# A change to a kernel

A Trainium2 kernel in Tile for eight cores. Each change is traced through the code before it is run; then its result is given, and at the end why.

## The inputs

From the reference program:

~~~python
kernel_name = 'mk_seq_postln_d1_jaxref_r8_38d937'
~~~

The reference program's inputs, by name, type and shape, before any split over the cores:

~~~text
L0_attn_u: bfloat16 [4, 1024, 128]
L0_attn_W_in: bfloat16 [256, 128]
L0_attn_log_lambda: bfloat16 [256]
L0_attn_W_out: bfloat16 [128, 256]
L0_attn_D: bfloat16 [128]
L0_ffn_ln1_w: bfloat16 [128]
L0_ffn_ln2_w: bfloat16 [128]
L0_ffn_Wq: bfloat16 [128, 128]
L0_ffn_bq: bfloat16 [128]
L0_ffn_Wk: bfloat16 [128, 32]
L0_ffn_bk: bfloat16 [32]
L0_ffn_Wv: bfloat16 [128, 32]
L0_ffn_bv: bfloat16 [32]
L0_ffn_qn_w: bfloat16 [8]
L0_ffn_kn_w: bfloat16 [8]
L0_ffn_Wg: bfloat16 [8, 8]
L0_ffn_bg: bfloat16 [8]
L0_ffn_Wo: bfloat16 [128, 128]
L0_ffn_bo: bfloat16 [128]
L0_ffn_Wr: bfloat16 [128, 8]
L0_ffn_br: bfloat16 [8]
L0_ffn_W1: bfloat16 [8, 128, 512]
L0_ffn_b1: bfloat16 [8, 512]
L0_ffn_W2: bfloat16 [8, 256, 128]
L0_ffn_b2: bfloat16 [8, 128]
~~~

## The kernel

This version passes the check below.

~~~python
import numpy as np
import ml_dtypes
import concourse.bass as bass
from concourse import mybir
BF = mybir.dt.bfloat16
F32 = mybir.dt.float32
I32 = mybir.dt.int32
ACTF = mybir.ActivationFunctionType
ALU = mybir.AluOpType
P = 128
NEG = -1.0e30
def input_shard_spec():
    return {"L0_attn_u": (("core_a", "core_b"), None, None)}
def _tables():
    inv_freq = 1.0 / 10000.0 ** (np.arange(0, 8, 2, dtype=np.float64) / 8.0)
    rope = np.zeros((2, P, 4, 2, 3, 8), np.float32)
    p = np.arange(P)
    for par in range(2):
        for c in range(4):
            toks = [128 * (2 * c + p // 64) + 64 * par + p % 64]
            for b in range(2):
                half = np.where(p < 64, par, 1 - par)
                toks.append(128 * (2 * c + b) + 64 * half + p % 64)
            for h in range(3):
                f = toks[h][:, None] * inv_freq[None, :]
                rope[par, :, c, 0, h, :] = np.concatenate([np.cos(f), np.cos(f)], 1)
                rope[par, :, c, 1, h, :] = np.concatenate([-np.sin(f), np.sin(f)], 1)
    kmask = np.zeros((2, P, 1), np.float32)
    kmask[0, 64:] = 1.0
    bdmask = (p[:, None] // 8 == p[None, :] // 8).astype(np.float32)
    rep = (np.arange(8)[:, None] == p[None, :] % 8).astype(np.float32)
    return rope, kmask, bdmask, rep
def kernel(tc, ins, outs):
    nc = tc.nc
    bf = ml_dtypes.bfloat16
    rope_np, kmask_np, bd_np, rep_np = _tables()
    rk_np = np.concatenate([rope_np.reshape(2, P, 192), kmask_np], 2)
    rope_d = nc.inline_tensor(rk_np.astype(bf), "rope_c")
    bd_d = nc.inline_tensor(bd_np.astype(bf), "bd_c")
    rep_d = nc.inline_tensor(rep_np.astype(bf), "rep_c")
    u, W_in, ll, W_out, D = (ins["L0_attn_" + n] for n in ("u", "W_in", "log_lambda", "W_out", "D"))
    (ln1_w, ln2_w, Wq, bq, Wk, bk, Wv, bv, qn_w, kn_w, Wg, bg, Wo, bo, Wr, br, W1, b1, W2, b2) = (
        ins["L0_ffn_" + n]
        for n in "ln1_w ln2_w Wq bq Wk bk Wv bv qn_w kn_w Wg bg Wo bo Wr br W1 b1 W2 b2".split()
    )
    out = outs[0]
    V, S, G, T = nc.vector, nc.scalar, nc.gpsimd, nc.tensor
    def col(ap):
        return ap[:].unsqueeze(1)
    def row(ap, n=P):
        return ap[:].partition_broadcast(n)
    with (
        tc.sbuf_pool(name="const", bufs=1) as cp,
        tc.sbuf_pool(name="work", bufs=2) as wp,
        tc.sbuf_pool(name="pt", bufs=4) as pp,
        tc.psum_pool(name="ps_s", bufs=2) as ps_s,
        tc.psum_pool(name="ps_a", bufs=1) as ps_a,
        tc.psum_pool(name="ps_m", bufs=3) as ps_m,
    ):
        def mm(o, l, r, start=True, stop=True, **k):
            return T.matmul(o, l, r, start=start, stop=stop, skip_group_check=True, **k)
        def psm(shape, dt=F32):
            return ps_m.tile(shape, dt, name="psm", tag="psm")
        def ct(shape, dt, name):
            return cp.tile(shape, dt, name=name)
        u_nat = ct([P, 8, P], BF, "u_nat")
        uv = u[0].rearrange("(b p) d -> p b d", p=P)
        win_nat = ct([P, 2, P], BF, "win_nat")
        wout_nat = ct([P, P, 2], BF, "wout_nat")
        llt = ct([P, 2], BF, "llt")
        Dt = ct([P, 1], BF, "Dt")
        l1 = ct([P, 2], BF, "l1")
        wqkv_n = ct([P, 192], BF, "wqkv_n")
        bqkv = ct([P, 192], BF, "bqkv")
        wqk = ct([P, 2, 8], BF, "wqk")
        rk = ct([P, 193], BF, "rk")
        sm8 = ct([8, 12], BF, "sm8")
        eyeb = ct([P, P], BF, "eyeb")
        eye = ct([P, P], F32, "eye")
        onec = ct([P, 1], BF, "onec")
        epsc = ct([P, 3], F32, "epsc")
        qpd = ct([P, 4, 4, 128], BF, "qpd")
        kpd = ct([P, 8, 128], BF, "kpd")
        vaug = ct([P, 8, 4, 9], BF, "vaug")
        lam = ct([P, 2], F32, "lam")
        oml = ct([P, 2], F32, "oml")
        el = ct([P, 2], F32, "el")
        winT = ct([P, 256], BF, "winT")
        uT = ct([P, 4, 2, 2, 64], BF, "uT")
        xs = [ct([P, 4, 2, 2, 64], BF, f"xs{h}") for h in range(2)]
        KT = ct([P, 8, 4, P], BF, "KT")
        Q4 = ct([P, 4, 4, P], BF, "Q4")
        x1b = ct([P, 4, P], F32, "x1b")
        x1s = ct([P, 4, P], F32, "x1s")
        rope = ct([P, 4, 2, 24, 8], BF, "rope")
        w8 = ct([P, 8], F32, "w8")
        woc = ct([P, 2, P], BF, "woc")
        wot = ct([P, 2, P], F32, "wot")
        wom = ct([P, 2], F32, "wom")
        Df = ct([P, 2], F32, "Df")
        dc = ct([P, P], BF, "dc")
        l1f = ct([P, 2], F32, "l1f")
        wqkv = ct([P, 192], BF, "wqkv")
        rep = ct([8, P], BF, "rep")
        bdm = ct([P, P], BF, "bdm")
        bo_b = ct([P, P], BF, "bo_b")
        wo_n = ct([P, P], BF, "wo_n")
        wr_n = ct([P, 8], BF, "wr_n")
        br_b = ct([P, 8], BF, "br_b")
        w1 = ct([P, 8, 512], BF, "w1")
        w2 = ct([P, 8, 2, P], BF, "w2")
        b1p = ct([16, 512], BF, "b1p")
        b2p = ct([16, P], BF, "b2p")
        one1 = ct([P, 1], F32, "one1")
        wgr = ct([8, 16, 8], BF, "wgr")
        wgbd = ct([P, P], BF, "wgbd")
        bgn = ct([P, 1], F32, "bgn")
        wrf = ct([P, 8], F32, "wrf")
        gather = [ct([P, 8, P], BF, f"gather{c}") for c in range(4)]
        mine = [ct([P, P], BF, f"mine{c}") for c in range(4)]
        rkv = rk[:, 0:192].rearrange("p (c t h d) -> p c t h d", c=4, t=2, h=3)
        kpv = kpd[:].rearrange("p b (g r) -> p b g r", g=4)
        qpv = qpd[:].rearrange("p c j (g r) -> p c (j g) r", g=4)
        spar = nc.gpsimd.partition_id() % 2
        tpar = nc.tensor.partition_id() % 2
        tpar = nc.tensor.snap(tpar)
        toth = nc.tensor.snap(1 - tpar)
        def half(t, c, sel):
            return t[:, c, :, bass.ds(sel, 1), :]
        def loads():
            D_ = nc.sync.dma_start
            D_(out=u_nat[:, 0:2, :], in_=uv[:, 0:2, :])
            nc.scalar.dma_start(out=llt[:], in_=ll[:].rearrange("(p h) -> p h", h=2))
            nc.scalar.dma_start(out=win_nat[:], in_=W_in[:, :].rearrange("(p h) d -> p h d", h=2))
            S.preload_act_table_set("natural_log_exp_and_others")
            D_(out=wout_nat[:], in_=W_out[:, :].rearrange("d (p h) -> d p h", h=2))
            nc.gpsimd.dma_start(out=Dt[:], in_=col(D))
            nc.gpsimd.dma_start(out=l1[:, 0:1], in_=col(ln1_w))
            nc.gpsimd.dma_start(
                out=rk[:], in_=rope_d[bass.ds(spar, 1), :, :].rearrange("o p a -> (o p) a"),
            )
            nc.gpsimd.dma_start(out=wqk[:, 0, :], in_=row(qn_w))
            nc.gpsimd.dma_start(out=wqk[:, 1, :], in_=row(kn_w))
            D_(out=u_nat[:, 2:4, :], in_=uv[:, 2:4, :])
            D_(out=wqkv_n[:, 0:128], in_=Wq[:, :])
            D_(out=wqkv_n[:, 128:160], in_=Wk[:, :])
            D_(out=wqkv_n[:, 160:192], in_=Wv[:, :])
            D_(out=u_nat[:, 4:6, :], in_=uv[:, 4:6, :])
            D_(out=bqkv[:, 0:128], in_=row(bq))
            D_(out=bqkv[:, 128:160], in_=row(bk))
            D_(out=bqkv[:, 160:192], in_=row(bv))
            D_(out=u_nat[:, 6:8, :], in_=uv[:, 6:8, :])
            D_(out=sm8[:, 2:3], in_=col(bg))
            D_(out=sm8[:, 3:11], in_=Wg[:, :])
            D_(out=rep[:], in_=rep_d[:, :])
            D_(out=bdm[:], in_=bd_d[:, :])
            D_(out=l1[:, 1:2], in_=col(ln2_w))
            D_(out=bo_b[:], in_=row(bo))
            D_(out=wo_n[:], in_=Wo[:, :])
            D_(out=wr_n[:], in_=Wr[:, :])
            D_(out=br_b[:], in_=row(br))
            D_(out=w1[:], in_=W1[:, :, :].rearrange("e d f -> d e f"))
            D_(out=w2[:], in_=W2[:, :, :].rearrange("e (h f) d -> f e h d", h=2))
            D_(out=b1p[0:8, :], in_=b1[:, :])
            D_(out=b2p[8:16, :], in_=b2[:, :])
        def expand_rope(c):
            for t in range(2):
                wr_ = wp.tile([P, 1, 8], F32, name="wr_")
                G.tensor_tensor(wr_[:, 0, :], rkv[:, c, t, 0, :], w8[:], ALU.mult)
                G.tensor_copy(rope[:, c, t, 0:16, :], wr_[:].to_broadcast([P, 16, 8]))
            for t in range(2):
                G.tensor_copy(
                    rope[:, c, t, 16:24, :].rearrange("p (b g) d -> p b g d", b=2),
                    rkv[:, c, t, 1:3, :].unsqueeze(2).to_broadcast([P, 2, 4, 8]),
                )
        heads = {}
        def head_in(c):
            hd = heads[c] = ps_s.tile([P, 2, 512], F32, name="hd", tag="sps")
            pt = hd[:, 0, :].bitcast(BF)
            for b in range(2):
                T.transpose(pt[:, 128 * b : 128 * b + 128], u_nat[:, 2 * c + b, :], eyeb[:])
            S.activation(uT[:, c].rearrange("p a b c -> p (a b c)"), pt[:, 0:256], ACTF.Copy)
        def head_proj(c):
            up = heads[c][:, 1, :].rearrange("p (h t) -> p h t", h=2)
            for h in range(2):
                mm(up[:, h, :], winT[:, 128 * h : 128 * h + 128], uT[:, c].rearrange("p a b c -> p (a b c)"))
        def scan(c, h):
            up = heads[c][:, 1, :].rearrange("p (h t) -> p h t", h=2)
            init = 0.0 if c == 0 else xs[h][:, c - 1, 1, 1, 63:64]
            V.tensor_tensor_scan(
                xs[h][:, c].rearrange("p a b c -> p (a b c)"),
                lam[:, h : h + 1].to_broadcast([P, 256]),
                up[:, h, :], init, ALU.mult, ALU.add,
            )
        def prep(c):
            zc = psm([P, 512])
            zcv = zc[:, 0:256].rearrange("p (b s i) -> p b s i", b=2, s=2)
            sels = ((0, tpar), (1, toth))
            for s_, sel in sels:
                mm(zcv[:, :, s_, :], dc[:], half(uT, c, sel), start=(s_ == 0), stop=False)
                mm(zcv[:, :, s_, :], eyeb[:], half(uT, c, sel), start=False, stop=False)
            for h in range(2):
                for s_, sel in sels:
                    mm(zcv[:, :, s_, :], woc[:, h, :], half(xs[h], c, sel), start=False, stop=(h == 1))
            yield
            z32 = wp.tile([P, 2, 2, 64], F32, name="z32")
            zv = z32[:].rearrange("p a b c -> p (a b c)")
            S.activation(zv, zc[:, 0:256], ACTF.Copy)
            yield
            zof = wp.tile([P, 2, 64], F32, name="zof")
            zcb = wp.tile([P, 3, 2, 64], BF, name="zcb")
            zcv2 = zcb[:].rearrange("p k b i -> p k (b i)")
            zsq = wp.tile([P, 3, 2, 64], BF, name="zsq")
            zsv = zsq[:].rearrange("p k b i -> p k (b i)")
            S.activation(zsq[:, 0:2].rearrange("p k b i -> p (k b i)"), zv, ACTF.Square)
            V.tensor_copy(zcb[:, 0:2].rearrange("p k b i -> p (k b i)"), zv)
            V.tensor_copy(zcb[:, 2], zcb[:, 0:2, 0, :])
            G.tensor_copy(zof[:], z32[:, :, 0, :])
            yield
            G.tensor_copy(zsq[:, 2], zsq[:, 0:2, 0, :])
            qk = zc
            st = zc[:, 256:259]
            zo = zc[:, 260:388]
            for b in range(2):
                mm(st[:, b : b + 1], zsv[:, b], onec[:])
            for b in range(2):
                o = qk[:, 128:256].rearrange("p (t b n) -> p b t n", t=2, b=2)[:, b]
                mm(o, zcv2[:, b], wqkv[:, 128:192].rearrange("p (t n) -> p t n", t=2))
            mm(qk[:, 0:128], zcv2[:, 2], wqkv[:, 0:128])
            mm(st[:, 2:3], zsv[:, 2], onec[:])
            yield
            vv = wp.tile([P, 4], F32, name="vv")
            S.activation(vv[:, 0:3], st, ACTF.Ln, scale=1.0 + 1e-6, bias=epsc[:, 0:1])
            av = wp.tile([P, 4], F32, name="av")
            S.activation(av[:, 0:3], vv[:, 0:3], ACTF.Exp, scale=-0.5)
            S.activation(vv[:, 3:4], st[:, 2:3], ACTF.Ln, bias=epsc[:, 1:2])
            S.activation(av[:, 3:4], vv[:, 3:4], ACTF.Exp, scale=-0.5)
            yield
            X = wp.tile([P, 192], BF, name="X")
            V.scalar_tensor_tensor(X[:, 0:128], qk[:, 0:128], av[:, 2:3], bqkv[:, 0:128], ALU.mult, ALU.add)
            for b in range(2):
                V.scalar_tensor_tensor(
                    X[:, 128 + 32 * b : 160 + 32 * b], qk[:, 128 + 32 * b : 160 + 32 * b], av[:, b : b + 1],
                    bqkv[:, 128:160], ALU.mult, ALU.add,
                )
            sq = wp.tile([P, 192], BF, name="sq")
            V.tensor_tensor(sq[:], X[:], X[:], ALU.mult)
            t1 = wp.tile([P, 192], BF, name="t1")
            V.tensor_tensor(t1[:], X[:], rope[:, c, 0].rearrange("p h d -> p (h d)"), ALU.mult)
            ss = wp.tile([P, 24], F32, name="ss")
            V.tensor_reduce(ss[:], sq[:].rearrange("p (h d) -> p h d", d=8), mybir.AxisListType.X, ALU.add)
            for b in range(2):
                V.scalar_tensor_tensor(
                    vaug[:, 2 * c + b, :, 0:8],
                    qk[:, 192 + 32 * b : 224 + 32 * b].rearrange("p (g d) -> p g d", d=8), av[:, b : b + 1],
                    bqkv[:, 160:192].rearrange("p (g d) -> p g d", d=8), ALU.mult, ALU.add,
                )
            yield
            T.transpose(zo, zof[:].rearrange("p b i -> p (b i)"), eye[:])
            S.activation(ss[:], ss[:], ACTF.Ln, scale=1.0 / 8, bias=epsc[:, 2:3])
            rr = wp.tile([P, 24], F32, name="rr")
            S.activation(rr[:], ss[:], ACTF.Exp, scale=-0.5)
            t2 = wp.tile([P, 192], BF, name="t2")
            t2v = t2[:].rearrange("p (h a d) -> p h a d", a=2, d=4)
            Xv = X[:].rearrange("p (h a d) -> p h a d", a=2, d=4)
            rv = rope[:, c, 1].rearrange("p h (a d) -> p h a d", a=2)
            for a in range(2):
                V.tensor_tensor(t2v[:, :, a, :], Xv[:, :, 1 - a, :], rv[:, :, a, :], ALU.mult)
            V.tensor_tensor(t1[:], t1[:], t2[:], ALU.add)
            yield
            V.tensor_tensor(
                kpv[:, 2 * c : 2 * c + 2, :, 0:8],
                t1[:, 128:192].rearrange("p (b g d) -> p b g d", b=2, d=8),
                rr[:, 16:24].rearrange("p (b g) -> p b g", b=2).unsqueeze(3).to_broadcast([P, 2, 4, 8]),
                ALU.mult,
            )
            V.tensor_tensor(
                qpd[:, c].rearrange("p j (g r) -> p j g r", g=4)[:, :, :, 0:8],
                t1[:, 0:128].rearrange("p (g j d) -> p j g d", j=4, d=8),
                rr[:, 0:16].rearrange("p (g j) -> p j g", j=4).unsqueeze(3).to_broadcast([P, 4, 4, 8]),
                ALU.mult,
            )
            V.tensor_scalar(x1s[:, c, :], zo, av[:, 3:4], None, ALU.mult)
            yield
            tk = psm([P, 1024], BF)
            tq = psm([P, 1024], BF)[:] if c == 0 else tk[:, 256:768]
            for b in range(2):
                T.transpose(tk[:, 128 * b : 128 * b + 128], kpd[:, 2 * c + b, :], eyeb[:])
            for j in range(4):
                T.transpose(tq[:, 128 * j : 128 * j + 128], qpd[:, c, j, :], eyeb[:])
            yield
            for g in range(4):
                r = slice(32 * g, 32 * g + 32)
                V.tensor_copy(KT[r, 2 * c : 2 * c + 2, g, :], tk[r, 0:256].rearrange("p (b k) -> p b k", b=2))
            S.activation(Q4[:, c].rearrange("p j q -> p (j q)"), tq[:, 0:512], ACTF.Copy)
            yield
        units = [(c, kb, gp) for c in range(4) for kb in range(2 * c + 2) for gp in range(2)]
        accs, prs, Os, spss = {}, {}, {}, {}
        def score(i):
            c, kb, gp = units[i]
            q0 = 64 if kb == 2 * c + 1 else 0
            sps = spss[i] = ps_s.tile([P, 2, 4, P], F32, name="sps", tag="sps")
            for gi in range(2):
                mm(sps[:, gi, :, q0:128], KT[:, kb, 2 * gp + gi, :], Q4[:, c, :, q0:128])
        def expo(i):
            c, kb, gp = units[i]
            q0 = 64 if kb == 2 * c + 1 else 0
            sps = spss.pop(i)
            pr = prs[i] = pp.tile([P, 2, 4, P], BF, name="pr")
            S.activation(
                pr[:].rearrange("p a j q -> p (a j) q")[:, :, q0:128],
                sps[:].rearrange("p a j q -> p (a j) q")[:, :, q0:128],
                ACTF.Exp,
            )
            if kb >= 2 * c:
                dq = pr[0:64].rearrange("p a j q -> p (a j) q")[:, :, q0 : q0 + 64]
                G.affine_select(
                    dq, dq, pattern=[[0, 8], [1, 64]], compare_op=ALU.is_ge, fill=0.0, base=0,
                    channel_multiplier=-1,
                )
        def weigh(i):
            c, kb, gp = units[i]
            q0 = 64 if kb == 2 * c + 1 else 0
            pr = prs.pop(i)
            if c not in accs:
                accs[c] = ps_a.tile([P, 16, 9], F32, name="acc", tag="acc")
            acc = accs[c]
            last = kb == 2 * c + 1
            for gi in range(2):
                g = 2 * gp + gi
                for j in range(4):
                    mm(
                        acc[q0:128, 4 * g + j, :], pr[:, gi, j, q0:128], vaug[:, kb, g, :],
                        start=(kb == 0 and g == 0 and j == 0), stop=last,
                    )
            if last and gp == 1:
                rden = wp.tile([P, 16], F32, name="rden")
                V.reciprocal(rden[:], acc[:, :, 8])
                O = Os[c] = wp.tile([P, 16, 8], BF, name="O")
                V.tensor_tensor(O[:], acc[:, :, 0:8], rden[:].unsqueeze(2).to_broadcast([P, 16, 8]), ALU.mult)
        def post(c):
            O = Os.pop(c)
            tail = c == 3
            pa = psm([P, 512])
            oT_ = pa[:, 0:64].bitcast(BF)
            T.transpose(oT_, O[:].rearrange("p h d -> p (h d)"), eyeb[:])
            G.tensor_tensor(x1b[:, c, :], x1s[:, c, :], bo_b[:], ALU.add)
            yield
            OT = wp.tile([P, P], BF, name="OT")
            V.tensor_copy(OT[:], oT_)
            yield
            gp_ = pa[:, 128:256]
            mm(gp_, wgbd[:], OT[:])
            yield
            tg = wp.tile([P, P], F32, name="tg")
            S.activation(tg[:], gp_, ACTF.Exp, bias=bgn[:], scale=-1.0)
            xT = psm([P, 512])[:, 0:128] if tail else pa[:, 0:128]
            mm(xT, x1b[:, c, :], eye[:], start=True, stop=False)
            yield
            V.tensor_scalar_add(tg[:], tg[:], 1.0)
            V.reciprocal(tg[:], tg[:])
            og = wp.tile([P, P], BF, name="og")
            V.tensor_tensor(og[:], tg[:], OT[:], ALU.mult)
            yield
            mm(xT, wo_n[:], og[:], start=False, stop=True)
            ao = pa[:, 256:384]
            mm(ao, og[:], wo_n[:])
            yield
            xTf = wp.tile([P, P], F32, name="xTf")
            S.activation(xTf[:], xT, ACTF.Copy)
            x2 = wp.tile([P, P], F32, name="x2")
            V.tensor_tensor(x2[:], ao, x1b[:, c, :], ALU.add)
            junk = wp.tile([P, P], F32, name="junk")
            ms = wp.tile([P, 1], F32, name="ms")
            V.tensor_tensor_reduce(
                out=junk[:], in0=x2[:], in1=x2[:], op0=ALU.mult, op1=ALU.add, scale=1.0 / P, scalar=1e-6,
                accum_out=ms[:],
            )
            yield
            lg = pa[:, 384:392]
            mm(lg, xTf[:], wrf[:])
            r2 = wp.tile([P, 1], F32, name="r2")
            lm = wp.tile([P, 1], F32, name="lm")
            s2 = wp.tile([P, 1], F32, name="s2")
            S.activation(lm[:], ms[:], ACTF.Ln)
            S.activation(r2[:], lm[:], ACTF.Exp, scale=-0.5)
            S.activation(s2[:], lm[:], ACTF.Exp, scale=0.5)
            xTb = wp.tile([P, P], BF, name="xTb")
            V.tensor_scalar(xTb[:], xTf[:], l1f[:, 1:2], None, ALU.mult)
            x12 = wp.tile([P, P], F32, name="x12")
            G.tensor_tensor(x12[:], x1s[:, c, :], x2[:], ALU.add)
            yield
            lgs = wp.tile([P, 8], F32, name="lgs")
            V.scalar_tensor_tensor(lgs[:], lg, r2[:], br_b[:], ALU.mult, ALU.add)
            mx = wp.tile([P, 1], F32, name="mx")
            V.tensor_reduce(mx[:], lgs[:], mybir.AxisListType.X, ALU.max)
            eq = wp.tile([P, 8], F32, name="eq")
            V.tensor_scalar(eq[:], lgs[:], mx[:], None, ALU.is_ge)
            cnt = wp.tile([P, 8], F32, name="cnt")
            V.tensor_tensor_scan(cnt[:], one1[:].to_broadcast([P, 8]), eq[:], 0.0, ALU.mult, ALU.add)
            yield
            oh = wp.tile([P, 16], BF, name="oh")
            V.scalar_tensor_tensor(oh[:, 0:8], cnt[:], 1.0, eq[:], ALU.is_equal, ALU.mult)
            V.tensor_scalar(oh[:, 8:16], oh[:, 0:8], r2[:], None, ALU.mult)
            yield
            mk = wp.tile([P, 8, P], BF, name="mk")
            hm = wp.tile([P, 8, P], BF, name="hm")
            if tail:
                mbs = ps_s.tile([P, 2, 4, P], F32, name="mbs", tag="sps")
                mb = [mbs[:, 0], mbs[:, 1]]
            else:
                mb = [None, None]
            def mask(i):
                if not tail:
                    t = psm([P, 4, P])
                    mb[i] = t[:]
                for e in range(4):
                    k = 8 + 4 * i + e
                    mm(mb[i][:, e, :], oh[:, k : k + 1].to_broadcast([P, P]), eyeb[:])
            def mask_out(i):
                S.activation(mk[:, 4 * i : 4 * i + 4, :], mb[i], ACTF.Copy)
            def mask_in(i):
                V.tensor_tensor(
                    hm[:, 4 * i : 4 * i + 4, :], mk[:, 4 * i : 4 * i + 4, :],
                    xTb[:].unsqueeze(1).to_broadcast([P, 4, P]), ALU.mult,
                )
            mask(0)
            yield
            mask_out(0)
            mask(1)
            oT = pa[:, 400:464].bitcast(BF)
            T.transpose(oT[0:16, :], oh[:], eyeb[:])
            yield
            mask_in(0)
            ohT = wp.tile([16, P], BF, name="ohT")
            V.tensor_copy(ohT[:], oT[0:16, :])
            mask_out(1)
            yield
            uu = psm([P, 4, P])
            mask_in(1)
            for e in range(8):
                for f in range(4):
                    mm(uu[:, f, :], w1[:, e, 128 * f : 128 * f + 128], hm[:, e, :],
                       start=(e == 0 and f == 0), stop=False)
                if e % 2 == 1:
                    yield
            for f in (2, 3, 0, 1):
                mm(uu[:, f, :], b1p[:, 128 * f : 128 * f + 128], ohT[:], start=False, stop=True)
            yy = pa[:, 0:128]
            mm(yy, ohT[:], b2p[:], start=True, stop=False)
            yield
            tt = wp.tile([P, 2, P], F32, name="tt")
            S.activation(tt[:], uu[:, 2:4, :], ACTF.Exp, scale=-1.0)
            yield
            V.tensor_scalar_add(tt[:], tt[:], 1.0)
            V.reciprocal(tt[:], tt[:])
            act = wp.tile([P, 2, P], BF, name="act")
            V.tensor_tensor(act[:], tt[:], uu[:, 0:2, :], ALU.mult)
            yield
            am = wp.tile([P, 2, 8, P], BF, name="am")
            for h in range(2):
                V.tensor_tensor(
                    am[:, h], mk[:], act[:, h, :].unsqueeze(1).to_broadcast([P, 8, P]), ALU.mult
                )
                yield
                for e in range(8):
                    mm(yy, am[:, h, e, :], w2[:, e, h, :], start=False, stop=(h == 1 and e == 7))
            yield
            z2 = wp.tile([P, P], F32, name="z2")
            V.scalar_tensor_tensor(z2[:], yy, s2[:], x12[:], ALU.mult, ALU.add)
            bs = wp.tile([P, 6], F32, name="bs")
            V.bn_stats(bs[:], z2[:])
            mv = wp.tile([P, 2], F32, name="mv")
            V.bn_aggr(mv[:], bs[:])
            yield
            rf = wp.tile([P, 1], F32, name="rf")
            S.activation(rf[:], mv[:, 1:2], ACTF.Ln, bias=epsc[:, 1:2])
            S.activation(rf[:], rf[:], ACTF.Exp, scale=-0.5)
            yield
            V.tensor_scalar(mine[c][:], z2[:], mv[:, 0:1], rf[:], ALU.subtract, ALU.mult)
            send(c)
            yield
        ov = out[:, :, :].rearrange("b (c h s i) d -> c h i b s d", c=4, h=2, s=2)
        def send(c):
            with tc.collective(replica_groups=[list(range(8))], shared_outs=[gather[c][:]], sems=1) as cc:
                (recv,) = cc.sems
                inc = cc.remote_dma_broadcast_einops(gather[c][:], mine[c][:], remote_sem=recv, repeat="R p f -> S p R f")
                cc.wait_inc(recv, inc, acquire=[gather[c][:]])
            for h in range(2):
                for s_ in range(2):
                    (nc.sync, nc.scalar if c == 3 else nc.sync)[s_].dma_start(
                        out=ov[c, h, :, :, s_, :],
                        in_=gather[c][64 * h : 64 * h + 64].rearrange("p (b s) d -> p b s d", s=2)[:, :, s_, :],
                    )
        def late_weights():
            pt = psm([P, 512])
            V.tensor_copy(wgr[:], sm8[:, 3:11].unsqueeze(1).to_broadcast([8, 16, 8]))
            mm(pt[:, 0:128], rep[:], wgr[:].rearrange("p a b -> p (a b)"))
            mm(pt[:, 128:129], rep[:], sm8[:, 2:3])
            V.tensor_tensor(wgbd[:], pt[:, 0:128], bdm[:], ALU.mult)
            V.tensor_scalar(bgn[:], pt[:, 128:129], -1.0, None, ALU.mult)
            V.tensor_copy(l1f[:, 1:2], l1[:, 1:2])
            V.tensor_scalar(wrf[:], wr_n[:], l1f[:, 1:2], None, ALU.mult)
        def step(g, n=1):
            for _ in range(n):
                next(g, None)
        E_ = mybir.EngineType
        with tc.manual_schedule(engines={E_.PE, E_.Activation, E_.DVE, E_.Pool}):
            V.memset(eyeb[:], 0.0)
            G.affine_select(eyeb[:], eyeb[:], pattern=[[-1, P]], compare_op=ALU.not_equal, fill=1.0, base=0,
                            channel_multiplier=1)
            V.memset(onec[:], 1.0 / P)
            for k, e in enumerate((1e-11, 1e-5, 1e-6)):
                V.memset(epsc[:, k : k + 1], e)
            V.memset(b1p[:], 0.0)
            V.memset(b2p[:], 0.0)
            V.memset(one1[:], 1.0)
            loads()
            V.memset(kpd[:], 0.0)
            V.memset(qpd[:], 0.0)
            V.tensor_copy(eye[:], eyeb[:])
            head_in(0)
            pt = psm([P, 1024], BF)
            for h in range(2):
                T.transpose(pt[:, 128 * h : 128 * h + 128], win_nat[:, h, :], eyeb[:])
            V.tensor_copy(winT[:], pt[:, 0:256])
            S.activation(el[:], llt[:], ACTF.Exp, scale=-1.0)
            V.tensor_scalar_add(el[:], el[:], 1.0)
            V.reciprocal(lam[:], el[:])
            V.tensor_scalar(oml[:], lam[:], -1.0, 1.0, ALU.mult, ALU.add)
            head_proj(0)
            pt = psm([P, 1024], BF)
            for h in range(2):
                T.transpose(pt[:, 128 * h : 128 * h + 128], wout_nat[:, :, h], eyeb[:])
            for h in range(2):
                S.activation(wot[:, h, :], pt[:, 128 * h : 128 * h + 128], ACTF.Copy, scale=oml[:, h : h + 1],
                             accum_out=wom[:, h : h + 1])
            scan(0, 0)
            V.tensor_copy(Df[:, 0:1], Dt[:])
            V.tensor_scalar(Df[:, 1:2], Dt[:], 1.0 / P, 1.0 / P, ALU.mult, ALU.add)
            V.tensor_scalar(dc[:], eye[:], Df[:, 0:1], Df[:, 1:2], ALU.mult, ALU.subtract)
            scan(0, 1)
            V.tensor_scalar(wom[:], wom[:], 1.0 / P, None, ALU.mult)
            for h in range(2):
                V.tensor_scalar(woc[:, h, :], wot[:, h, :], wom[:, h : h + 1], None, ALU.subtract)
            head_in(1)
            head_proj(1)
            for c in range(4):
                for h in range(2):
                    G.memset(qpv[64 * h : 64 * h + 64, c, :, 9 + 2 * c + h], NEG)
            G.memset(kpv[:, :, :, 8], 1.0)
            for b in range(8):
                G.tensor_copy(kpv[:, b, :, 9 + b], rk[:, 192:193].to_broadcast([P, 4]))
            G.memset(vaug[:, :, :, 8], 1.0)
            G.tensor_tensor(w8[:], wqk[:, 0, :], wqk[:, 1, :], ALU.mult)
            G.tensor_scalar(w8[:], w8[:], 8.0 ** -0.5, None, ALU.mult)
            expand_rope(0)
            pr_ = [prep(c) for c in range(4)]
            step(pr_[0])
            V.tensor_copy(l1f[:, 0:1], l1[:, 0:1])
            V.tensor_scalar(wqkv[:], wqkv_n[:], l1f[:, 0:1], None, ALU.mult)
            scan(1, 0)
            step(pr_[0])
            step(pr_[0])
            V.memset(KT[:, 0:4], 0.0)
            head_in(2)
            head_proj(2)
            step(pr_[0])
            expand_rope(1)
            scan(1, 1)
            step(pr_[0])
            step(pr_[1])
            step(pr_[0])
            step(pr_[1])
            step(pr_[0])
            step(pr_[1])
            step(pr_[0])
            step(pr_[1])
            step(pr_[0])
            scan(2, 0)
            head_in(3)
            head_proj(3)
            step(pr_[1])
            step(pr_[0])
            scan(2, 1)
            step(pr_[0])
            scan(3, 0)
            scan(3, 1)
            G.memset(KT[:, 4:8], 0.0)
            expand_rope(2)
            expand_rope(3)
            late = iter((late_weights,))
            n = len(units)
            posts = {}
            first = {c: [i for i in range(n) if units[i][0] == c][0] for c in range(4)}
            score(0)
            for i in range(n):
                c = units[i][0]
                expo(i)
                if i + 1 < n:
                    if units[i + 1][0] != c:
                        step(pr_[c + 1], 20)
                    score(i + 1)
                if i >= 2:
                    weigh(i - 2)
                    if units[i - 2][0] != units[i - 1][0]:
                        for k in list(posts):
                            step(posts.pop(k), 60)
                        posts[units[i - 2][0]] = post(units[i - 2][0])
                if i == 5:
                    late_weights()
                if c == 0:
                    step(pr_[1], 2)
                    step(pr_[2], 1)
                elif c == 1:
                    step(pr_[2], 1)
                elif c == 2:
                    step(pr_[3], 1)
                for k in sorted(posts):
                    step(posts[k], 2 if k == c - 1 else 2)
            weigh(n - 2)
            weigh(n - 1)
            for k in sorted(posts):
                step(posts[k], 40)
            step(post(3), 40)
~~~

## The check

Each version is built for the chip and then run in the instruction-level simulator with its race detector on. The run must end, and the outputs must be finite and agree with the reference within bounds. A version can fail by a data race, a semaphore race, a deadlock, NaN or inf, wrong values, a read of memory that it has not written, or a refusal by the build. The simulator fills memory that was never written with NaN and refuses most reads of bytes that still belong to an earlier tile. Tile gives a tile its slot at its first write; tiles of one tag take their slots in the order in which the code first writes them, while other ready work may be reordered; a deadlock over slots is found when the kernel is built. The race detector takes semaphore waits and drains, with what follows from them, as order. Queue order serves between TensorE's matmuls and transposes, except in the row-tile case below; on another engine it does not order a compute instruction's write after an earlier compute instruction's read, whatever the distance. It also counts as data races, when nothing orders them, two engines on one PSUM bank and 32-partition quadrant, reads included; two matmuls from different row tiles of one tiling mode into one bank and quadrant; and two Pool instructions in which different Q7 cores both read or both write the same 16 partitions, the cores being counted from each operand's start partition. A wait on an engine's compute instruction covers its earlier compute instructions. Most reads of SBUF or PSUM bytes last written under another tensor's name are refused, padding included.

## Change 1, to the kernel above

~~~diff
--- before.py
+++ after.py
@@ -193,6 +193,7 @@
                 up[:, h, :], init, ALU.mult, ALU.add,
             )
         def prep(c):
+            yield 1
             zc = psm([P, 512])
             zcv = zc[:, 0:256].rearrange("p (b s i) -> p b s i", b=2, s=2)
             sels = ((0, tpar), (1, toth))
@@ -202,11 +203,11 @@
             for h in range(2):
                 for s_, sel in sels:
                     mm(zcv[:, :, s_, :], woc[:, h, :], half(xs[h], c, sel), start=False, stop=(h == 1))
-            yield
+            yield 1
             z32 = wp.tile([P, 2, 2, 64], F32, name="z32")
             zv = z32[:].rearrange("p a b c -> p (a b c)")
             S.activation(zv, zc[:, 0:256], ACTF.Copy)
-            yield
+            yield 0
             zof = wp.tile([P, 2, 64], F32, name="zof")
             zcb = wp.tile([P, 3, 2, 64], BF, name="zcb")
             zcv2 = zcb[:].rearrange("p k b i -> p k (b i)")
@@ -216,7 +217,7 @@
             V.tensor_copy(zcb[:, 0:2].rearrange("p k b i -> p (k b i)"), zv)
             V.tensor_copy(zcb[:, 2], zcb[:, 0:2, 0, :])
             G.tensor_copy(zof[:], z32[:, :, 0, :])
-            yield
+            yield 1
             G.tensor_copy(zsq[:, 2], zsq[:, 0:2, 0, :])
             qk = zc
             st = zc[:, 256:259]
@@ -228,14 +229,14 @@
                 mm(o, zcv2[:, b], wqkv[:, 128:192].rearrange("p (t n) -> p t n", t=2))
             mm(qk[:, 0:128], zcv2[:, 2], wqkv[:, 0:128])
             mm(st[:, 2:3], zsv[:, 2], onec[:])
-            yield
+            yield 1
             vv = wp.tile([P, 4], F32, name="vv")
             S.activation(vv[:, 0:3], st, ACTF.Ln, scale=1.0 + 1e-6, bias=epsc[:, 0:1])
             av = wp.tile([P, 4], F32, name="av")
             S.activation(av[:, 0:3], vv[:, 0:3], ACTF.Exp, scale=-0.5)
             S.activation(vv[:, 3:4], st[:, 2:3], ACTF.Ln, bias=epsc[:, 1:2])
             S.activation(av[:, 3:4], vv[:, 3:4], ACTF.Exp, scale=-0.5)
-            yield
+            yield 0
             X = wp.tile([P, 192], BF, name="X")
             V.scalar_tensor_tensor(X[:, 0:128], qk[:, 0:128], av[:, 2:3], bqkv[:, 0:128], ALU.mult, ALU.add)
             for b in range(2):
@@ -255,8 +256,9 @@
                     qk[:, 192 + 32 * b : 224 + 32 * b].rearrange("p (g d) -> p g d", d=8), av[:, b : b + 1],
                     bqkv[:, 160:192].rearrange("p (g d) -> p g d", d=8), ALU.mult, ALU.add,
                 )
-            yield
+            yield 1
             T.transpose(zo, zof[:].rearrange("p b i -> p (b i)"), eye[:])
+            yield 1
             S.activation(ss[:], ss[:], ACTF.Ln, scale=1.0 / 8, bias=epsc[:, 2:3])
             rr = wp.tile([P, 24], F32, name="rr")
             S.activation(rr[:], ss[:], ACTF.Exp, scale=-0.5)
@@ -267,7 +269,7 @@
             for a in range(2):
                 V.tensor_tensor(t2v[:, :, a, :], Xv[:, :, 1 - a, :], rv[:, :, a, :], ALU.mult)
             V.tensor_tensor(t1[:], t1[:], t2[:], ALU.add)
-            yield
+            yield 0
             V.tensor_tensor(
                 kpv[:, 2 * c : 2 * c + 2, :, 0:8],
                 t1[:, 128:192].rearrange("p (b g d) -> p b g d", b=2, d=8),
@@ -281,19 +283,19 @@
                 ALU.mult,
             )
             V.tensor_scalar(x1s[:, c, :], zo, av[:, 3:4], None, ALU.mult)
-            yield
+            yield 1
             tk = psm([P, 1024], BF)
             tq = psm([P, 1024], BF)[:] if c == 0 else tk[:, 256:768]
             for b in range(2):
                 T.transpose(tk[:, 128 * b : 128 * b + 128], kpd[:, 2 * c + b, :], eyeb[:])
             for j in range(4):
                 T.transpose(tq[:, 128 * j : 128 * j + 128], qpd[:, c, j, :], eyeb[:])
-            yield
+            yield 1
             for g in range(4):
                 r = slice(32 * g, 32 * g + 32)
                 V.tensor_copy(KT[r, 2 * c : 2 * c + 2, g, :], tk[r, 0:256].rearrange("p (b k) -> p b k", b=2))
             S.activation(Q4[:, c].rearrange("p j q -> p (j q)"), tq[:, 0:512], ACTF.Copy)
-            yield
+            yield 1
         units = [(c, kb, gp) for c in range(4) for kb in range(2 * c + 2) for gp in range(2)]
         accs, prs, Os, spss = {}, {}, {}, {}
         def score(i):
@@ -341,31 +343,34 @@
         def post(c):
             O = Os.pop(c)
             tail = c == 3
+            yield 1
             pa = psm([P, 512])
             oT_ = pa[:, 0:64].bitcast(BF)
             T.transpose(oT_, O[:].rearrange("p h d -> p (h d)"), eyeb[:])
             G.tensor_tensor(x1b[:, c, :], x1s[:, c, :], bo_b[:], ALU.add)
-            yield
+            yield 1
             OT = wp.tile([P, P], BF, name="OT")
             V.tensor_copy(OT[:], oT_)
-            yield
+            yield 1
             gp_ = pa[:, 128:256]
             mm(gp_, wgbd[:], OT[:])
-            yield
+            xT = psm([P, 512])[:, 0:128] if tail else pa[:, 0:128]
+            if tail:
+                mm(xT, x1b[:, c, :], eye[:], start=True, stop=False)
+            yield 1
             tg = wp.tile([P, P], F32, name="tg")
             S.activation(tg[:], gp_, ACTF.Exp, bias=bgn[:], scale=-1.0)
-            xT = psm([P, 512])[:, 0:128] if tail else pa[:, 0:128]
-            mm(xT, x1b[:, c, :], eye[:], start=True, stop=False)
-            yield
-            V.tensor_scalar_add(tg[:], tg[:], 1.0)
-            V.reciprocal(tg[:], tg[:])
+            S.activation(tg[:], tg[:], ACTF.Ln, bias=1.0)
+            S.activation(tg[:], tg[:], ACTF.Exp, scale=-1.0)
             og = wp.tile([P, P], BF, name="og")
             V.tensor_tensor(og[:], tg[:], OT[:], ALU.mult)
-            yield
+            yield 1
+            if not tail:
+                mm(xT, x1b[:, c, :], eye[:], start=True, stop=False)
             mm(xT, wo_n[:], og[:], start=False, stop=True)
             ao = pa[:, 256:384]
             mm(ao, og[:], wo_n[:])
-            yield
+            yield 1
             xTf = wp.tile([P, P], F32, name="xTf")
             S.activation(xTf[:], xT, ACTF.Copy)
             x2 = wp.tile([P, P], F32, name="x2")
@@ -376,7 +381,9 @@
                 out=junk[:], in0=x2[:], in1=x2[:], op0=ALU.mult, op1=ALU.add, scale=1.0 / P, scalar=1e-6,
                 accum_out=ms[:],
             )
-            yield
+            xTb = wp.tile([P, P], BF, name="xTb")
+            V.tensor_scalar(xTb[:], xTf[:], l1f[:, 1:2], None, ALU.mult)
+            yield 1
             lg = pa[:, 384:392]
             mm(lg, xTf[:], wrf[:])
             r2 = wp.tile([P, 1], F32, name="r2")
@@ -385,11 +392,9 @@
             S.activation(lm[:], ms[:], ACTF.Ln)
             S.activation(r2[:], lm[:], ACTF.Exp, scale=-0.5)
             S.activation(s2[:], lm[:], ACTF.Exp, scale=0.5)
-            xTb = wp.tile([P, P], BF, name="xTb")
-            V.tensor_scalar(xTb[:], xTf[:], l1f[:, 1:2], None, ALU.mult)
             x12 = wp.tile([P, P], F32, name="x12")
             G.tensor_tensor(x12[:], x1s[:, c, :], x2[:], ALU.add)
-            yield
+            yield 1
             lgs = wp.tile([P, 8], F32, name="lgs")
             V.scalar_tensor_tensor(lgs[:], lg, r2[:], br_b[:], ALU.mult, ALU.add)
             mx = wp.tile([P, 1], F32, name="mx")
@@ -398,11 +403,10 @@
             V.tensor_scalar(eq[:], lgs[:], mx[:], None, ALU.is_ge)
             cnt = wp.tile([P, 8], F32, name="cnt")
             V.tensor_tensor_scan(cnt[:], one1[:].to_broadcast([P, 8]), eq[:], 0.0, ALU.mult, ALU.add)
-            yield
             oh = wp.tile([P, 16], BF, name="oh")
             V.scalar_tensor_tensor(oh[:, 0:8], cnt[:], 1.0, eq[:], ALU.is_equal, ALU.mult)
             V.tensor_scalar(oh[:, 8:16], oh[:, 0:8], r2[:], None, ALU.mult)
-            yield
+            yield 1
             mk = wp.tile([P, 8, P], BF, name="mk")
             hm = wp.tile([P, 8, P], BF, name="hm")
             if tail:
@@ -424,62 +428,70 @@
                     hm[:, 4 * i : 4 * i + 4, :], mk[:, 4 * i : 4 * i + 4, :],
                     xTb[:].unsqueeze(1).to_broadcast([P, 4, P]), ALU.mult,
                 )
-            mask(0)
-            yield
-            mask_out(0)
-            mask(1)
             oT = pa[:, 400:464].bitcast(BF)
             T.transpose(oT[0:16, :], oh[:], eyeb[:])
-            yield
-            mask_in(0)
+            mask(0)
+            yield 1
+            mask_out(0)
             ohT = wp.tile([16, P], BF, name="ohT")
             V.tensor_copy(ohT[:], oT[0:16, :])
+            mask_in(0)
+            yield 1
+            mask(1)
+            yield 1
             mask_out(1)
-            yield
+            mask_in(1)
+            yield 1
             uu = psm([P, 4, P])
-            mask_in(1)
-            for e in range(8):
+            def up_(e):
                 for f in range(4):
                     mm(uu[:, f, :], w1[:, e, 128 * f : 128 * f + 128], hm[:, e, :],
                        start=(e == 0 and f == 0), stop=False)
-                if e % 2 == 1:
-                    yield
+            for e in range(3):
+                up_(e)
+            yield 1
+            yield 1
+            for e in range(3, 6):
+                up_(e)
+            yield 1
+            yield 1
+            for e in range(6, 8):
+                up_(e)
             for f in (2, 3, 0, 1):
                 mm(uu[:, f, :], b1p[:, 128 * f : 128 * f + 128], ohT[:], start=False, stop=True)
             yy = pa[:, 0:128]
             mm(yy, ohT[:], b2p[:], start=True, stop=False)
-            yield
+            yield 1
             tt = wp.tile([P, 2, P], F32, name="tt")
             S.activation(tt[:], uu[:, 2:4, :], ACTF.Exp, scale=-1.0)
-            yield
-            V.tensor_scalar_add(tt[:], tt[:], 1.0)
-            V.reciprocal(tt[:], tt[:])
+            S.activation(tt[:], tt[:], ACTF.Ln, bias=1.0)
+            S.activation(tt[:], tt[:], ACTF.Exp, scale=-1.0)
             act = wp.tile([P, 2, P], BF, name="act")
             V.tensor_tensor(act[:], tt[:], uu[:, 0:2, :], ALU.mult)
-            yield
+            yield 1
             am = wp.tile([P, 2, 8, P], BF, name="am")
             for h in range(2):
+                yield 1
                 V.tensor_tensor(
                     am[:, h], mk[:], act[:, h, :].unsqueeze(1).to_broadcast([P, 8, P]), ALU.mult
                 )
-                yield
+                yield 1
                 for e in range(8):
                     mm(yy, am[:, h, e, :], w2[:, e, h, :], start=False, stop=(h == 1 and e == 7))
-            yield
+            yield 1
             z2 = wp.tile([P, P], F32, name="z2")
             V.scalar_tensor_tensor(z2[:], yy, s2[:], x12[:], ALU.mult, ALU.add)
             bs = wp.tile([P, 6], F32, name="bs")
             V.bn_stats(bs[:], z2[:])
             mv = wp.tile([P, 2], F32, name="mv")
             V.bn_aggr(mv[:], bs[:])
-            yield
+            yield 1
             rf = wp.tile([P, 1], F32, name="rf")
             S.activation(rf[:], mv[:, 1:2], ACTF.Ln, bias=epsc[:, 1:2])
             S.activation(rf[:], rf[:], ACTF.Exp, scale=-0.5)
-            yield
+            yield 1
             V.tensor_scalar(mine[c][:], z2[:], mv[:, 0:1], rf[:], ALU.subtract, ALU.mult)
             send(c)
-            yield
         ov = out[:, :, :].rearrange("b (c h s i) d -> c h i b s d", c=4, h=2, s=2)
         def send(c):
             with tc.collective(replica_groups=[list(range(8))], shared_outs=[gather[c][:]], sems=1) as cc:
@@ -504,6 +516,9 @@
         def step(g, n=1):
             for _ in range(n):
                 next(g, None)
+        def advance(g):
+            while next(g, 1) == 0:
+                pass
         E_ = mybir.EngineType
         with tc.manual_schedule(engines={E_.PE, E_.Activation, E_.DVE, E_.Pool}):
             V.memset(eyeb[:], 0.0)
@@ -557,6 +572,8 @@
             expand_rope(0)
             pr_ = [prep(c) for c in range(4)]
             step(pr_[0])
+            step(pr_[1])
+            step(pr_[0])
             V.tensor_copy(l1f[:, 0:1], l1[:, 0:1])
             V.tensor_scalar(wqkv[:], wqkv_n[:], l1f[:, 0:1], None, ALU.mult)
             scan(1, 0)
@@ -589,37 +606,30 @@
             G.memset(KT[:, 4:8], 0.0)
             expand_rope(2)
             expand_rope(3)
-            late = iter((late_weights,))
             n = len(units)
-            posts = {}
-            first = {c: [i for i in range(n) if units[i][0] == c][0] for c in range(4)}
+            gens = [(0, pr_[1]), (2, pr_[2]), (11, pr_[3])]
+            starts = {0: 0, 1: 0, 2: 0}
             score(0)
             for i in range(n):
                 c = units[i][0]
+                if i == 4:
+                    late_weights()
+                live = [g for t, g in gens if i >= t]
+                for g in live:
+                    advance(g)
                 expo(i)
                 if i + 1 < n:
                     if units[i + 1][0] != c:
                         step(pr_[c + 1], 20)
                     score(i + 1)
-                if i >= 2:
-                    weigh(i - 2)
-                    if units[i - 2][0] != units[i - 1][0]:
-                        for k in list(posts):
-                            step(posts.pop(k), 60)
-                        posts[units[i - 2][0]] = post(units[i - 2][0])
-                if i == 5:
-                    late_weights()
-                if c == 0:
-                    step(pr_[1], 2)
-                    step(pr_[2], 1)
-                elif c == 1:
-                    step(pr_[2], 1)
-                elif c == 2:
-                    step(pr_[3], 1)
-                for k in sorted(posts):
-                    step(posts[k], 2 if k == c - 1 else 2)
-            weigh(n - 2)
+                if i >= 1:
+                    weigh(i - 1)
+                    k = units[i - 1][0]
+                    if k != c:
+                        gens.append((i + (4 if k == 1 else 1), post(k)))
+                for g in live:
+                    advance(g)
             weigh(n - 1)
-            for k in sorted(posts):
-                step(posts[k], 40)
-            step(post(3), 40)
+            for t, g in gens:
+                step(g, 60)
+            step(post(3), 60)
~~~

### Trace

1. Hunks in order.
 - `prep`: a leading `yield 1`; every yield becomes 0 or 1; one new yield falls between `T.transpose(zo, ...)` and the `ss` activations.
 - `post`: a leading yield. `xT`'s opening matmul moves (tail: after `gp_`; otherwise: just before `wo_n`). Add and reciprocal on `tg` and `tt` become Ln with `bias=1.0`, then Exp with `scale=-1.0`. `xTb` moves earlier, `oT` goes before `mask(0)`, and `mask(1)` gets its own segment. `uu` is regrouped 3/3/2.
 - `advance` is added; the prologue gains two steps.
 - The main loop uses `gens`, `weigh(i - 1)`, and `late_weights` at i=4.
 - Tags touched: `psm` (3 one-bank slots), `sps` (2 two-bank slots), `acc` (1), `pr` (4), and the work tags (2 each).

2. Prologue. Number `prep`'s work segments 1 to 11: zc, z32, casts, projections, av, X, zo transpose, rr/t2, kpd/qpd/x1s, tk/tq, KT/Q4. The first `step(pr_[0])` and `step(pr_[1])` only reach the leading yields, and the third step runs pr0 segment 1. The two steps after `scan(1, 0)` run segments 2 and 3, and the step after `head_proj(2)` runs 4. After `scan(1, 1)` the alternation is pr0-5, pr1-1, pr0-6, pr1-2, pr0-7, pr1-3, pr0-8, pr1-4, pr0-9; then pr1-5, pr0-10, `scan(2, 1)`, pr0-11. Does the extra yield leave `Q4[:, 0]` unwritten before `score(0)`? No, because segment 11 is the last step shown. pr1-1 reads `xs[h][:, 1]` after both scans of chunk 1.

3. `psm` in the prologue. The two weight transposes are evacuated by `winT` and `wot`; zc0 and zc1 then hold two slots. pr0-10 needs tk and tq while zc1 is live. zc0's last reader is `V.tensor_scalar(x1s...)` in segment 9, already issued, so tk + tq + zc1 = 3. This fits exactly.

4. `sps`: `head_in(2)` needs head 0 released, and `scan(0, 1)` precedes it. `head_in(3)` needs head 1, whose `scan(1, 1)` precedes it. `score(0)` follows `scan(2, 1)` and `score(1)` follows `scan(3, 1)`. No wait points forward.

5. Main loop. Units: c=0 is i 0..3, c=1 is 4..11, c=2 is 12..23, c=3 is 24..39. Each live generator gets two advances per trip.
 - pr1 starts at the 0-yield after segment 5. i=0: 6, then 7. i=1: 8+9, then 10. i=2: 11, then the end. `score(4)` is issued at i=3, after that.
 - pr2: i=2: leading yield, then 1. i=3: 2+3, then 4. i=4: 5+6, then 7. i=5: 8+9, then 10. i=6: 11. `score(12)` is at i=11.
 - pr3: i=11: leading yield, then 1, and so on; i=15: 11. `score(24)` is at i=23.
 Does `advance` stall or overrun on an ended generator? `next(g, 1)` gives 1, so the loop ends.

6. Posts. At i=4, `weigh(3)` writes `Os[0]`, and post0 enters with t=5. post1 enters with t=16 and post2 with t=25. The `Os.pop` line runs only at the first advance, after the write. post0: pa at i=5 (second advance), OT and gp_ at 6, og then xT/ao at 7, xTf/x2/xTb then lg at 8, oh then mask(0) at 9, mask_out(0) then mask(1) at 10, mask_out(1) then uu at 11, act at 14, z2 at 17, send at 18. post1 is 11 trips later and post2 20 trips later, so it sends at 38.

7. Can `psm` run out? At i=4 `late_weights` has its pt and zc2. At i=5, tk2 and pa0. At i=9 and 10, pa0 and one mask tile. At i=11, zc3, pa0 and uu: three, with both mask tiles already read by `mask_out`. At i=14, segment 9 releases zc3 before tk3 and `act` releases uu. At i=16..17, pa0 and pa1; at i=25..28, pa1 and pa2 with uu1 released at i=25. The tail has pa, xT and uu, its masks being in `sps`. The maximum is three, and each release is issued before the allocation that needs it.

8. Other tags. Posts 0/1 and 1/2 overlap, never three, so two work slots suffice; preps likewise. The loop holds only a few `pr` tiles, well under four. `score(i+1)` needs the `sps` tile that `expo(i-1)` already read. `acc` of chunk 1 first appears in `weigh(4)` at i=5, after `O` of chunk 0. Final units: `weigh(38)` inside at i=39, `weigh(39)` after, then `post(3)`. None is lost or doubled.

9. Written bits in pa. The Trainium skill's PSUM page says a starting matmul clears the bits of the whole bank in its quadrants, so open groups matter. Non-tail: `mm(xT, x1b..., start=True)` is followed directly by `mm(xT, wo_n...)` without start, then `ao` starts once xT is complete. gp_ is data already read by `tg`, and only bits are cleared. The oT_ bytes under xT were read by `OT`. Tail: xT is alone in its bank, so gp_'s start cannot hit it. `oT`'s transpose comes before `yy` opens; afterwards only non-start matmuls enter pa. uu gets e = 0..2, 3..5, 6..7, one start at e=0, f=0, and the bias closes it. All eight experts are summed.

10. New activations. exp(-x), then Ln(1·e + 1), then Exp(-·) gives 1/(1+e^-x), the former value. The argument of Ln is at least 1. Both functions sit in the preloaded `natural_log_exp_and_others` set, which the ScalarE page of the Trainium skill lists as holding exp and ln. Their errors (hundreds of ULP for exp) are far below the bf16 rounding of `og` and `act`. In place on one tile of the same shape, ordered by Tile's tracking. Is `bias=1.0` legal as a float, when other biases use `epsc`? The ScalarE page states that bias may be an immediate; whether the builder accepts the float is not printed, and a refusal remains a small doubt.

11. First reads after moves. `xTb` reads xTf, written in the same segment, and `l1f[:, 1:2]`, written by `late_weights` at i=4. `wgbd`, `bgn` and `wrf` are likewise ready before post0 reads them at i=6 onwards. The tail's x1b is added two segments before its matmul. `oh` is complete before `oT` and the masks, in issue order, with semaphores from Tile.

12. Sends stay in order 0, 1, 2, 3 on every core, each with its own `mine` and `gather` tile, so no buffer is reused between them. The inside of `tc.collective` is not printed, but its call is unaltered and all cores run one order.

13. Weighing: no slot cycle, no cleared open group and no unwritten read appears. The riskiest spot is the three-tile `psm` moment at i=11, closed by `mask_out(1)` being issued before `uu`; the next is the float bias. The forecast is a pass.

Verdict before the run: it passes the check (chance of passing: 88 in 100).

### Result

The version passed the check.

## Why change 1 passed

A near version read memory that it had not written, or went out of bounds:

~~~text
concourse.bass_interp.WorkerFailure: Worker process crashed during simulation: 1 (exit code 1), 2 (exit code 1), 3 (exit code 1), 4 (exit code 1), 5 (exit code 1), 6 (exit code 1), 7 (exit code 1), 8 (exit code 1)
Worker 1 raised RuntimeError: Attempt to read data for sbuf tensor wgbd_162 (id: 56) accessed memory that's uninitialized
(The other workers' errors are in this exception's `raised`, and on stderr.)
~~~

From that version to this one:

~~~diff
--- before.py
+++ after.py
@@ -613,5 +613,5 @@
             for i in range(n):
                 c = units[i][0]
-                if i == 8:
+                if i == 4:
                     late_weights()
                 live = [g for t, g in gens if i >= t]
~~~

The easiest place to break is where `late_weights` falls against the new post schedule. `weigh(3)` runs at i=4, so `gens.append((i + (4 if k == 1 else 1), post(k)))` gives post0 the trip t=5. Each trip has two advances: at i=5 the leading yield and then `pa`; at i=6 `OT` and then `mm(gp_, wgbd[:], OT[:])`. That matmul is the first read of `wgbd`, whose only write is `V.tensor_tensor(wgbd[:], pt[:, 0:128], bdm[:], ALU.mult)` in `late_weights`.

Here `if i == 4:` puts the write two trips before the read. The near version has `if i == 8:`, so the i=6 matmul is issued before anything has written the tile; its message names `wgbd` as uninitialized. Tile orders a read after writes already issued and cannot pull a later write in front of it. The deciding rule, from the check and the message, is that a matmul's read must follow a write of the bytes it reads.

In the kernel before the change, `late_weights()` stood at i=5, before that trip stepped post0 at all. The pool also holds: at i=11 `mask_out(1)` is issued before `uu` takes the third `psm` bank.

On a chip. No chip run of this version is shown, and a pass in the simulator leaves that open.

The trace in hindsight. The forecast was right. Step 11 decided it: it puts `late_weights` at i=4 and post0's reads "at i=6 onwards", exactly the margin that the near version loses. Step 6's schedule, recounted, gives the same trips, with sends at 18, 29 and 38. Step 7's count of at most three `psm` tiles also recounts. Step 13 named the `psm` moment as riskiest and left out the `late_weights` margin, though step 11 had closed it. The pass settles step 10's doubt whether the builder accepts the float `bias=1.0`. Step 12 rested on the unprinted inside of `tc.collective`.

To carry over. When a change reschedules generators and moves a one-time setup call, count the trip of the first read, outside the call, of the bytes that it writes in each tile, and check that the call is issued before it.
